# A change to a kernel

A Trainium2 kernel in raw Bass. Each change is traced through the code before it is run; then its result is given, and at the end why.

## The inputs

From the reference program:

~~~python
kernel_name = 'mk_decoder_preln_d2_seqx_r4_6996e3'
~~~

The reference program's inputs, by name, type and shape:

~~~text
x: float32 [32, 128, 256]
ctx_1024: float32 [32, 128, 256]
fside_BxS2_0: float32 [32, 128]
L0_attn_Wq: float32 [256, 256]
L0_attn_bq: float32 [256]
L0_attn_Wk: float32 [256, 256]
L0_attn_bk: float32 [256]
L0_attn_Wv: float32 [256, 256]
L0_attn_bv: float32 [256]
L0_attn_Wo: float32 [256, 256]
L0_attn_bo: float32 [256]
L0_attn_scale: float32 [1]
L0_xattn_Wq_w: float32 [256, 256]
L0_xattn_Wq_b: float32 [256]
L0_xattn_Wk_w: float32 [256, 256]
L0_xattn_Wk_b: float32 [256]
L0_xattn_Wv_w: float32 [256, 256]
L0_xattn_Wv_b: float32 [256]
L0_ffn_router_w: float32 [256, 8]
L0_ffn_router_b: float32 [8]
L0_ffn_expert_w: float32 [8, 256, 256]
L0_ffn_expert_b: float32 [8, 256]
L1_attn_W_qkv: float32 [256, 768]
L1_attn_W_out: float32 [256, 256]
L1_xattn_Wq: float32 [256, 256]
L1_xattn_Wkv: float32 [256, 512]
L1_xattn_Wo: float32 [256, 256]
L1_xattn_q_norm_w: float32 [16]
L1_xattn_k_norm_w: float32 [16]
L1_ffn_clip_x: float32 [1]
L1_ffn_clip_down: float32 [1]
L1_ffn_w_gate: float32 [704, 256]
L1_ffn_w_up: float32 [704, 256]
L1_ffn_w_down: float32 [256, 704]
~~~

## The kernel

This version passes the check below. Parts that the changes do not touch are left out, as marked.

~~~python
import numpy as np
import concourse.bass as bass
from concourse import mybir
from contextlib import ExitStack
F32 = mybir.dt.float32
# ... lines 6 to 11 stand in the diff
B, S, D = 32, 128, 256
P = 128
KC = D // P
H, HD = 16, 16
HG = 4
E = 8
I = 704
IC = -(-I // P)
EPS = 1e-5
RMS_EPS = float(np.finfo(np.float32).eps)
QMAX = 127.0
# ... lines 23 to 28 stand in the diff
    if isinstance(value, int) and value <= 0:
        return
    eng.wait_ge(sem, value)
def pipeline(eng, body, depth, turn=2, count=B):
    last = count + depth - 1
# ... lines 34 to 50 left out
def seq(x, b):
    if isinstance(b, int):
        return x[:, b, :]
    return x[:, bass.ds(b, 1), :].rearrange("p a d -> p (a d)")
# ... lines 55 to 58 left out
class Norm:
    def __init__(self, ctx, nc, name, sem):
# ... lines 61 to 64 left out
        self.mean_done = sem("mean_done")
        self.eps_added = sem("eps_added")
        self.rstd_done = sem("rstd_done")
def norm_statistics(dve, n, k, x, b, par):
    waits(dve, n.rstd_done, b - 1)
    dve.bn_stats(n.stats[:, par, :], seq(x, b))
    dve.drain()
    dve.bn_aggr(n.mean_var[:, par, :], n.stats[:, par, :]).then_inc(n.mean_done, 1)
def norm_rstd(pool, n, k, b, par):
    pool.wait_ge(n.mean_done, b + 1)
    pool.tensor_tensor(n.var_eps[:, par, :], n.mean_var[:, par, 1:2], k.eps[:, 0:1], ALU.add).then_inc(n.eps_added, 1)
# ... lines 76 to 82 stand in the diff
    with ExitStack() as ctx:
        sems = []
        def sb(n, shape, dt=F32):
            return ctx.enter_context(nc.sbuf_tensor(f"{name}_{n}", shape, dt))
        def bank(n):
            return ctx.enter_context(nc.psum_tensor(f"{name}_{n}", [P, 512], F32))
        def sem(n):
            sems.append(ctx.enter_context(nc.semaphore(f"{name}_{n}")))
            return sems[-1]
        split = isinstance(w_in, tuple)
        rotated = rope is not None or batch_rope is not None
        late = batch_rope is not None
# ... lines 95 to 97 left out
        norm = Norm(ctx, nc, name, sem)
        xn = sb("xn", [P, 2, D])
        xn_t = sb("xn_t", [P, 2, KC, S], F32R if x_split else F32)
        if x_split:
            xn_low = sb("xn_low", [P, 2, KC, S], F32R)
            xn_low_done = sem("xn_low_done")
        if ctx_t is not None:
            c_t = sb("c_t", [P, 2, KC, S])
            c_loaded = [sem(f"c_loaded{i}") for i in range(2)]
            if split:
                c_high = sb("c_high", [P, 2, KC, S], F32R)
                c_low = sb("c_low", [P, 2, KC, S], F32R)
                c_high_done, c_low_done = sem("c_high_done"), sem("c_low_done")
        if rotated:
            qk = sb("qk", [P, 2 * D])
            by_cos = sb("by_cos", [P, 2 * D])
            by_sin = sb("by_sin", [P, 2 * D])
            qk_rot = sb("qk_rot", [P, 2 * D])
        if late:
# ... lines 117 to 130 stand in the diff
        o_n = sb("o_n", [P, D])
        o_t = sb("o_t", [P, KC, S])
        if by_position:
# ... lines 134 to 136 left out
        score_banks = [bank(f"scores{i}") for i in range(HG)]
        vm_bank, qk_bank, turn_bank, o_bank = map(bank, ("vm_bank", "qk_bank", "turn_bank", "o_bank"))
        v_p, neg_max_p = vm_bank[:, 0:D], vm_bank[:, D:D + S]
# ... lines 140 to 142 left out
        (v_ready, xn_done, xn_tp_done, xn_t_done, qk_p_done, v_p_done, v_done, qk_done, cos_done,
         sin_done, rot_done, qkt_p_done, qk_t_done, scores_done, max_done, high_done, parts_done,
         max_p_done, max_t_done, shifted, exp_done, zeroed, pv_done, o_wide_done, o_rows_done,
         share_done, o_n_done, o_tp_done, o_t_done, out_p_done, x_biased, x_done) = map(sem, (
# ... lines 147 to 155 left out
        if ctx_t is not None:
            @block.sync
            def _(sp):
                def load(b, par):
                    waits(sp, c_low_done if split else v_p_done, b - 1)
# ... lines 161 to 170 left out
        def _(pe):
            for s, n in loads:
                pe.wait_ge(s, n)
            def turn_x(b, par):
                pe.wait_ge(xn_done, b + 1)
                if late:
                    waits(pe, v_done, b - 1)
                    waits(pe, max_t_done, b - 3)
# ... lines 179 to 187 left out
            def project_qk(b, par):
                pe.wait_ge(xn_t_done, b + 1)
                waits(pe, qk_t_done if not rotated else squared if late else qk_done, b)
# ... lines 191 to 198 left out
                elif split:
# ... lines 200 to 203 left out
                    pe.wait_ge(c_high_done, b + 1)
                    for n, (left, right) in enumerate(((c_high, w_high), (c_high, w_low),
                                                       (c_low, w_high))):
                        if n == 2:
                            pe.wait_ge(c_low_done, b + 1)
# ... lines 209 to 219 left out
            def project_v(b, par):
                waits(pe, v_done, b)
                waits(pe, max_t_done, b - 1)
# ... lines 223 to 234 left out
                last.then_inc(v_p_done, 1)
            def turn_qk(b):
                pe.wait_ge(rot_done, b + 1)
# ... lines 238 to 247 left out
            def scores(b, par):
                waits(pe, exp_done, 4 * b)
                pe.wait_ge(qk_t_done, b + 1)
                for j in range(4):
                    for g in range(HG):
                        c, _, half = head_rows(group_heads(g)[j])
                        strip = slice(32 * g, 32 * g + 32)
                        last = pe.matmul(score_banks[g][:, j * S:(j + 1) * S],
                                         q_t[strip, par, c, :], k_t[strip, par, half, c, :],
                                         start=j == 0, stop=True, skip_group_check=True)
                        if (mask is None or mask_by_dve) and j == 3:
# ... lines 259 to 267 stand in the diff
                    for g in range(HG):
                        c, _, half = head_rows(group_heads(g)[j])
                        strip = slice(32 * g, 32 * g + 32)
                        pe.matmul(score_banks[g][:, j * S:(j + 1) * S],
                                  k_t[strip, par, half, c, :], q_t[strip, par, c, :],
                                  start=j == 0, stop=True, skip_group_check=True)
            def turn_max(b):
                pe.wait_ge(parts_done, b + 1)
                pe.wait_ge(v_done, upto(b + 2))
                if late:
                    pe.wait_ge(xn_t_done, upto(b + 4))
                pe.transpose(neg_max_p, neg_max_parts[:].rearrange("p g r -> p (g r)").bitcast(F32),
# ... lines 280 to 292 stand in the diff
                pe.wait_ge(v_done, b + 1)
                waits(pe, x_done, b)
                for h in range(H):
                    g, j, strip = h % 8 // 2, 2 * (h // 8) + h % 2, 32 * (h % 4)
                    last = pe.matmul(o_bank[strip:strip + 32, h // 4 * S:(h // 4 + 1) * S],
                                     v[:, vbuf, h, :], probs_t[:, g, j, :], start=True, stop=True,
                                     skip_group_check=True)
                    if h >= H - 4:
# ... lines 301 to 344 left out
        def _(dve):
            def head_max(b, g):
                dve.wait_ge(scores_done, 4 * b + g + 1)
# ... lines 348 to 354 left out
                else:
                    dve.tensor_reduce(neg_max[:, g, :],
                                      score_banks[g][:].rearrange("p (j s) -> p j s", j=4),
                                      axis=AX.X, op=ALU.max, negate=True).then_inc(max_done, 1)
# ... lines 359 to 371 left out
            def by_cosines(b, tab):
                dve.wait_ge(qk_done, b + 1)
                waits(dve, rot_done, b)
                cos = tab[:, 0:2 * HD].rearrange("p (a d) -> p a d", a=2)
                dve.tensor_tensor(by_cos[:].rearrange("p (a h d) -> p a h d", a=2, h=H),
                                  qk[:].rearrange("p (a h d) -> p a h d", a=2, h=H),
                                  cos[:, :, None, :].broadcast_to([P, 2, H, HD]),
                                  ALU.mult).then_inc(cos_done, 1)
            def body(t, phase, live):
                par, xp = phase % 2, (phase - XN) % 2
# ... lines 382 to 401 left out
                if live(QK) and late:
                    b = t - QK
                    dve.wait_ge(rms_done, b + 1)
                    dve.wait_ge(turned, b + 1)
                    waits(dve, qkt_p_done, b)
                    dve.tensor_tensor(qk_rot[:].rearrange("p (h d) -> p h d", d=HD),
                                      by_cos[:].rearrange("p (h d) -> p h d", d=HD),
                                      rms[:, :, None].broadcast_to([P, 2 * H, HD]),
                                      ALU.mult).then_inc(rot_done, 1)
# ... lines 411 to 413 left out
                if live(PR) and rotated and not late:
                    b = t - PR
                    dve.wait_ge(qk_p_done, b + 1)
# ... lines 417 to 423 stand in the diff
                    dve.reciprocal(share[:], o_rows[:, :, HD]).then_inc(share_done, 1)
                    dve.wait_ge(share_done, b + 1)
                    waits(dve, o_tp_done, b)
# ... lines 427 to 436 stand in the diff
                if live(XN) and x_split:
                    b = t - XN
                    dve.wait_ge(xn_t_done, b + 1)
                    waits(dve, v_p_done, b - 1)
# ... lines 441 to 454 stand in the diff
                    waits(dve, out_p_done, b)
                    dve.tensor_copy(o_t[:].rearrange("p c t -> p (c t)"), o_tp).then_inc(o_t_done, 1)
                if live(PR) and rotated:
                    b = t - PR
                    dve.wait_ge(sin_done, b + 1)
                    dve.wait_ge(cos_done, b + 1)
                    if not late:
                        waits(dve, qkt_p_done, b)
                        dve.tensor_tensor(qk_rot[:], by_cos[:], by_sin[:], ALU.add).then_inc(rot_done, 1)
                    else:
                        dve.tensor_tensor(by_cos[:], by_cos[:], by_sin[:], ALU.add).then_inc(turned, 1)
                if live(PR) and qkv_bias is not None:
                    b = t - PR
                    dve.wait_ge(v_p_done, b + 1)
# ... lines 469 to 471 left out
                    dve.tensor_tensor(v[:, (phase - PR) % 4, :, 0:HD],
                                      v_p.rearrange("p (h d) -> p h d", d=HD),
                                      qkv_bias[:, 2 * D:3 * D].rearrange("p (h d) -> p h d", d=HD),
                                      ALU.add).then_inc(v_done, 1)
# ... lines 476 to 478 left out
                if live(PV):
# ... lines 480 to 483 left out
                    dve.tensor_tensor(seq(x, b), out_p, seq(x, b), ALU.add).then_inc(x_done, 1)
# ... lines 485 to 489 left out
        def _(act):
# ... lines 491 to 495 left out
            def copy_qk_t(b, par):
                src = turn_bank if rotated else qk_bank
                act.wait_ge(qkt_p_done if rotated else qk_p_done, b + 1)
# ... lines 499 to 505 left out
            def body(t, phase, live):
                xp = (phase - XN) % 2
                if live(QK) and not late:
                    copy_qk_t(t - QK, (phase - QK) % 2)
                if live(XN) and ctx_t is not None and split:
                    b = t - XN
                    act.wait_ge(c_loaded[xp], 8 * (b - xp) + 16)
                    waits(act, v_p_done, b - 1)
                    act.activation(c_high[:, xp, :, :].rearrange("p c t -> p (c t)"),
                                   c_t[:, xp, :, :].rearrange("p c t -> p (c t)"), ACT.Copy
                                   ).then_inc(c_high_done, 1)
                if live(PV):
# ... lines 518 to 520 left out
                    act.activation(o_wide[:], o_bank[:], ACT.Copy).then_inc(o_wide_done, 1)
                if live(XN):
                    b = t - XN
                    act.wait_ge(xn_tp_done, b + 1)
                    waits(act, v_p_done, b - 1)
                    act.activation(xn_t[:, xp, :, :].rearrange("p c t -> p (c t)"), xn_tp,
                                   ACT.Copy).then_inc(xn_t_done, 1)
                if live(PR) and late:
                    b = t - PR
# ... lines 530 to 532 left out
                    act.activation(qk[:], qk_bank[:], ACT.Copy).then_inc(qk_done, 1)
                    waits(act, summed, b)
                    act.activation(squares[:], qk_bank[:], ACT.Square).then_inc(squared, 1)
                if live(SC):
# ... lines 537 to 543 stand in the diff
                    exps(t - SC, 0)
                if live(PV) and not turn_by_dve:
                    b = t - PV
                    act.wait_ge(o_tp_done, b + 1)
                    waits(act, out_p_done, b)
                    act.activation(o_t[:].rearrange("p c t -> p (c t)"), o_tp,
                                   ACT.Copy).then_inc(o_t_done, 1)
# ... lines 551 to 553 left out
                if live(PR) and qkv_bias is None:
                    b = t - PR
                    if isinstance(t, int) and t == PR:
                        act.wait_ge(v_ready, 2)
                    act.wait_ge(v_p_done, b + 1)
                    waits(act, pv_done, 4 * b - 12)
                    act.activation(v[:, (phase - PR) % 4, :, 0:HD],
                                   v_p.rearrange("p (h d) -> p h d", d=HD), ACT.Copy).then_inc(v_done, 1)
# ... lines 562 to 570 stand in the diff
                    pool.tensor_tensor(seq(x, b), seq(x, b), out_bias[:], ALU.add
                                       ).then_inc(x_biased, 1)
                if live(PR) and rotated:
                    b = t - PR
                    pool.wait_ge(qk_done, b + 1)
                    waits(pool, turned if late else rot_done, b)
                    tab = rope if not late else seq(batch_rope, b)
                    sin = tab[:, 2 * HD:4 * HD].rearrange("p (a f d) -> p a f d", a=2, f=2)
                    dst = by_sin[:].rearrange("p (a h f d) -> p a h f d", a=2, h=H, f=2)
                    src = qk[:].rearrange("p (a h f d) -> p a h f d", a=2, h=H, f=2)
                    for f in range(2):
                        last = pool.tensor_tensor(dst[:, :, :, f, :], src[:, :, :, 1 - f, :],
                                                  sin[:, :, f, :][:, :, None, :].broadcast_to(
                                                      [P, 2, H, HD // 2]), ALU.mult)
                    last.then_inc(sin_done, 1)
                if live(SC) and by_position:
                    b = t - SC
                    for g in range(HG):
                        pool.wait_ge(exp_done, 4 * b + g + 1)
                        pool.tensor_tensor(arrived[:, g:g + 1], k.eps[:, 0:1], k.eps[:, 0:1], ALU.add)
                        pool.affine_select(probs_t[:, g, :, :], probs_t[:, g, :, :], [[0, 4], [1, S]],
                                           ALU.is_ge, 0.0, base=0, channel_multiplier=-1
# ... lines 593 to 605 stand in the diff
        blocks.close()
        clear(nc, sems)
def context_attention(nc, name, x, k, w_in, q_bias, k_bias, v_bias, ctx_t, loads,
                      pool_after=None):
    with ExitStack() as ctx:
        sems = []
        def sb(n, shape, dt=F32):
            return ctx.enter_context(nc.sbuf_tensor(f"{name}_{n}", shape, dt))
        def bank(n):
            return ctx.enter_context(nc.psum_tensor(f"{name}_{n}", [P, 512], F32))
        def sem(n):
            sems.append(ctx.enter_context(nc.semaphore(f"{name}_{n}")))
            return sems[-1]
        norm = Norm(ctx, nc, name, sem)
        xn = sb("xn", [P, 2, D])
        xn_t = sb("xn_t", [P, 2, KC, S])
        c_t = sb("c_t", [P, 2, KC, S])
# ... lines 623 to 633 left out
        c_loaded = [sem(f"c_loaded{i}") for i in range(2)]
        (xn_done, xn_tp_done, xn_t_done, q_p_done, k_p_done, v_p_done, v_done, q_t_done, k_t_done,
         scores_done, max_done, exp_done, share_done, pt_p_done, pt_done, out_p_done, x_done) = map(
             sem, ("xn_done", "xn_tp_done", "xn_t_done", "q_p_done", "k_p_done", "v_p_done", "v_done",
# ... lines 638 to 655 left out
        def _(pe):
            for s, n in loads:
                pe.wait_ge(s, n)
            def body(t, phase, live):
# ... lines 660 to 668 left out
                if live(3):
# ... lines 670 to 672 left out
                    pe.transpose(pt_bank[:, 0:S], probs[:, other, :], k.ident[:]).then_inc(pt_p_done, 1)
                if live(2):
# ... lines 675 to 681 left out
                    last.then_inc(scores_done, 1)
                if live(1):
# ... lines 684 to 689 left out
                    last.then_inc(v_p_done, 1)
# ... lines 691 to 714 left out
        def _(dve):
            def body(t, phase, live):
# ... lines 717 to 722 left out
                if live(2):
                    b = t - 2
                    dve.wait_ge(scores_done, b + 1)
# ... lines 726 to 730 left out
                if live(1):
                    b = t - 1
                    dve.wait_ge(v_p_done, b + 1)
                    waits(dve, out_p_done, b - 3)
                    dve.tensor_tensor(v[:, (phase - 1) % 4, :], v_bank[:, 0:D], v_bias[:],
                                      ALU.add).then_inc(v_done, 1)
# ... lines 737 to 742 left out
                if live(1):
                    dve.wait_ge(q_p_done, b + 1)
                    waits(dve, scores_done, b - 1)
# ... lines 746 to 749 left out
                if live(2):
                    b = t - 2
                    dve.wait_ge(exp_done, b + 1)
                    dve.reciprocal(share[:, (phase - 2) % 4, :], total[:, par, :]).then_inc(share_done, 1)
                if live(3):
# ... lines 755 to 757 left out
                    dve.scalar_tensor_tensor(seq(x, b), out_bank[:, 0:D], share[:, (phase - 3) % 4, :],
                                             seq(x, b), ALU.mult, ALU.add).then_inc(x_done, 1)
            pipeline(dve, body, 4, 4)
        @block.scalar
        def _(act):
            def body(t, phase, live):
                par, other = phase % 2, 1 - phase % 2
                if live(1):
# ... lines 766 to 768 left out
                    act.activation(xn_t[:, other, :, :].rearrange("p c t -> p (c t)"),
                                   xn_tp, ACT.Copy).then_inc(xn_t_done, 1)
# ... lines 771 to 778 left out
                if live(1):
                    b = t - 1
                    act.wait_ge(k_p_done, b + 1)
                    waits(act, scores_done, b - 1)
# ... lines 783 to 797 left out
def experts(nc, name, x, k, w_router, router_bias, w_experts, expert_bias, loads,
            pool_after=None):
    with ExitStack() as ctx:
        sems = []
        def sb(n, shape, dt=F32):
            return ctx.enter_context(nc.sbuf_tensor(f"{name}_{n}", shape, dt))
        def bank(n):
            return ctx.enter_context(nc.psum_tensor(f"{name}_{n}", [P, 512], F32))
        def sem(n):
            sems.append(ctx.enter_context(nc.semaphore(f"{name}_{n}")))
            return sems[-1]
        norm = Norm(ctx, nc, name, sem)
# ... lines 810 to 826 left out
        (xn_done, xn_tp_done, xn_t_done, logits_p_done, logits_done, top_done, best_done, max_done,
         exp_done, best_f_done, gate_done, weight_done, weight_tp_done, weight_t_done, pair_done,
         bias_done, added, xn_high_done, xn_low_done) = map(sem, (
# ... lines 830 to 992 left out
UT = U * S
# ... lines 994 to 997 left out
def quantised_ffn(nc, name, x, k, w_gate, w_up, w_down, clips, out, loads):
    with ExitStack() as ctx:
        def sb(n, shape, dt=F32, c=ctx):
            return c.enter_context(nc.sbuf_tensor(f"{name}_{n}", shape, dt))
        def bank(n, c, dt=F32):
            return c.enter_context(nc.psum_tensor(f"{name}_{n}", [P, 2048 // (4 if dt == F32 else 2)], dt))
        def sem(n):
# ... lines 1005 to 1036 left out
        with ExitStack() as part:
# ... lines 1038 to 1043 left out
            scale = dict(gate=gate_scale, up=up_scale, down=down_scale)
# ... lines 1045 to 1092 left out
            def _(act):
                act.activation(exps[:], clips[:], ACT.Exp, scale=-1.0).then_inc(sig_exp, 1)
                for number, n in enumerate(names):
                    act.wait_ge(inverted, number + 1)
                    for c in range(shapes[n][1]):
                        last = act.activation(raw[n][:, c, :], raw[n][:, c, :], ACT.Copy, bias=ROUND,
                                              scale=inverse[n][:, c:c + 1])
# ... lines 1100 to 1123 left out
            def _(dve):
# ... lines 1125 to 1156 left out
                for c in range(KC):
                    dve.tensor_scalar(diagonal[:, c, :], k.ident[:], down_scale[:, c:c + 1], None,
                                      ALU.mult).then_inc(diag_done, 1)
# ... lines 1160 to 1180 left out
        with ExitStack() as part:
# ... lines 1182 to 1188 left out
            (zeroed, scaled, clipped, x_ints_done, x_turned2, x_ints_t_done, gate_done, up_done,
             silu_done, hidden_done, hidden_maxed, h_maxed, h_turned, h_taken, h_spread, sc) = map(
                 sem, ("zeroed", "scaled", "clipped", "x_ints_done", "x_turned2", "x_ints_t_done",
# ... lines 1192 to 1195 left out
            def _(pe):
                def body(t, par, live):
# ... lines 1198 to 1208 left out
                    if live(3):
                        u = t - 3
                        pe.wait_ge(x_ints_t_done, u + 1)
                        for i in range(IC):
                            n = IC * u + i
                            for w_t, banks, freed, done in (
# ... lines 1215 to 1222 left out
                                last.then_inc(done, 1)
# ... lines 1224 to 1226 left out
            def _(act):
                def body(t, par, live):
# ... lines 1229 to 1240 left out
                    if live(2):
# ... lines 1242 to 1244 left out
                        act.activation(x_ints_t[:, par, :, :].rearrange("p c t -> p (c t)"),
                                       turn_bank[:], ACT.Copy).then_inc(x_ints_t_done, 1)
                    if live(3):
                        silus(2, 4)
                    if live(0):
                        act.activation(unit(xn_all, t), unit(xn_all, t), ACT.Copy, bias=ROUND,
                                       scale=act_inverse[:, 0:1]).then_inc(scaled, 1)
# ... lines 1252 to 1265 left out
            def _(dve):
                dve.memset(hidden_max[:], 0.0).then_inc(zeroed, 1)
                dve.wait_ge(zeroed, 1)
                def body(t, par, live):
# ... lines 1270 to 1274 left out
                    if live(3):
                        u = t - 3
                        for i in range(IC):
# ... lines 1278 to 1288 left out
                            dve.scalar_tensor_tensor(dst, up_banks[i % 3][0:r, :],
                                                     up_scale[0:r, i:i + 1], silu[0:r, i % 3, :],
                                                     ALU.mult, ALU.mult).then_inc(hidden_done, 1)
# ... lines 1292 to 1302 left out
                dve.tensor_scalar(act_scale[:, 1:2], max_bank[:, P:P + 1], sig[:, 1:2], 1.0 / QMAX,
                                  ALU.mult, ALU.mult).then_inc(sc, 1)
# ... lines 1305 to 1309 left out
        with ExitStack() as part:
# ... lines 1311 to 1313 left out
            h_scaled, h_clipped, h_ints_done, down_done, addend_done, x_done = map(sem, (
                "h_scaled", "h_clipped", "h_ints_done", "down_done", "addend_done", "x_done"))
            stored = [sem(f"stored{i}") for i in range(UNITS)]
# ... lines 1317 to 1324 left out
            def _(dve):
                def body(t, par, live):
                    if live(0):
                        for r, lo, hi in parts:
                            h = hidden_part(t, r, lo, hi)
                            dve.tensor_scalar(h, h, act_inverse[0:r, 1:2], ROUND,
                                              ALU.mult, ALU.add).then_inc(h_scaled, 1)
# ... lines 1332 to 1337 left out
                    if live(1):
                        u = t - 1
                        for s in range(U):
# ... lines 1341 to 1343 left out
                            dve.tensor_tensor(addend[:, s, :], out_banks[s][:, 0:D], down_row[:],
                                              ALU.mult).then_inc(addend_done, 1)
# ... lines 1346 to 1359 left out
            def _(pe):
                def body(t, par, live):
                    pe.wait_ge(h_ints_done, 2 * t + 2)
                    for s in range(U):
                        waits(pe, addend_done, U * (t - 1) + s + 1)
                        for i in range(IC):
                            at = i * UT + s * S
# ... lines 1367 to 1389 left out
def decoder(nc, a, out):
    with ExitStack() as ctx:
        def sb(n, shape, dt=F32, c=ctx):
            return c.enter_context(nc.sbuf_tensor(n, shape, dt))
        def sem(n):
# ... lines 1395 to 1424 stand in the diff
            for n, shape in (("L0_attn_w_in", [P, KC, 3 * D]), ("L0_attn_w_out", [P, KC, D]),
                             ("L0_xattn_w_in", [P, KC, 3 * D]), ("L0_router", [P, KC, E]),
                             ("L0_experts", [P, KC, E * D]), ("L1_attn_w_in", [P, KC, 3 * D]),
                             ("L1_attn_w_out", [P, KC, D]), ("L1_xattn_w_in", [P, KC, 3 * D]),
                             ("L1_xattn_w_out", [P, KC, D])):
                weights[n] = big(f"{n}_sb", shape)
                loaded[n] = (sem(f"{n}_loaded"), 16)
# ... lines 1432 to 1439 left out
            for n in ("L0_attn_w_in", "L0_experts", "L1_xattn_w_in"):
                high[n] = big(f"{n}_high", list(weights[n].shape), F32R)
                low[n] = big(f"{n}_low", list(weights[n].shape), F32R)
                halved[n] = sem(f"{n}_halved")
# ... lines 1444 to 1451 left out
            with ExitStack() as part:
                scale = sb("l0_scale", [P, 1], F32, part)
# ... lines 1454 to 1460 left out
                small = [sem(f"small{i}") for i in range(10)]
                sin_angle, cos_angle, sin_done, chain = map(sem, ("sin_angle", "cos_angle",
# ... lines 1463 to 1475 left out
                row_loads = [sem(f"row{i}") for i in range(4)]
# ... lines 1477 to 1504 left out
                def _(dve):
                    steps = [0]
                    def step(instruction):
                        steps[0] += 1
                        instruction.then_inc(chain, 1)
                        dve.wait_ge(chain, steps[0])
# ... lines 1511 to 1523 stand in the diff
                    dve.tensor_scalar(norm_w[:, 1, :], norm_w[:, 1, :], HD ** 0.5, None, ALU.mult)
                    step(dve.tensor_tensor(angle[:], pos[:, :, None].broadcast_to([P, B, HD // 2]),
                                           table["freq"][:, None, :].broadcast_to([P, B, HD // 2]), ALU.mult))
                    step(dve.tensor_scalar(turns[:], angle[:], 1.0 / TWO_PI, ROUND, ALU.mult, ALU.add))
                    step(dve.tensor_scalar(turns[:], turns[:], -ROUND, None, ALU.add))
                    for part_of in PI_PARTS:
                        step(dve.scalar_tensor_tensor(angle[:], turns[:], -part_of, angle[:],
                                                      ALU.mult, ALU.add))
# ... lines 1532 to 1544 left out
                    half = HD // 2
                    for which in range(2):
                        for f in range(2):
                            w = norm_w[:, which, f * half:(f + 1) * half]
                            v = norm_w[:, which, (1 - f) * half:(2 - f) * half]
                            at = which * HD + f * half
                            dve.tensor_tensor(l1_rope[:, :, at:at + half], cosine[:],
                                              w[:, None, :].broadcast_to([P, B, half]), ALU.mult)
                            last = dve.tensor_tensor(
                                l1_rope[:, :, 2 * HD + at:2 * HD + at + half],
                                (minus_sine, sine)[f][:],
                                v[:, None, :].broadcast_to([P, B, half]), ALU.mult)
                    last.then_inc(k.constants_done, 1)
            w = weights
# ... lines 1559 to 1565 stand in the diff
            context_attention(nc, "l0x", x, k, w["L0_xattn_w_in"], l0_xattn_bq, l0_xattn_bk,
                              rows_of["L0_xattn_bv"], a["ctx_t"], [loaded["L0_xattn_w_in"]],
                              pool_after=lambda pool: halve(pool, "L0_experts", [1]))
            experts(nc, "l0f", x, k, w["L0_router"], rows_of["L0_router_b"], (high["L0_experts"], low["L0_experts"]),
                    expert_bias, [loaded["L0_router"], (halved["L0_experts"], 2 * KC)],
                    pool_after=lambda pool: halve(pool, "L1_xattn_w_in", range(KC)))
            heads_attention(nc, "l1a", x, k, w["L1_attn_w_in"], w["L1_attn_w_out"], mask=window, keep=table["keep"],
                            scale=HD ** -0.5, loads=[loaded["L1_attn_w_in"], loaded["L1_attn_w_out"]])
# ... lines 1574 to 1578 left out
PI_PARTS = [6.28125, float(np.float32(0.0019350051879882812)),
            float(TWO_PI - 6.28125 - np.float32(0.0019350051879882812))]
PI_BELOW = float(np.nextafter(np.float32(np.pi), np.float32(0)))
def constants():
    half = HD // 2
    freq = (10000.0 ** (-np.arange(0, HD, 2, dtype=np.float32) / np.float32(HD))).astype(np.float32)
    angle = (np.arange(S, dtype=np.float32)[:, None] * freq).astype(np.float32).astype(np.float64)
    cos, sin = np.cos(angle), np.sin(angle)
    rope = np.concatenate([cos, cos, cos, cos, -sin, sin, -sin, sin], 1).astype(np.float32)
# ... lines 1588 to 1597 stand in the diff
    import concourse.bacc as _bacc
    from concourse import mybir as _mybir
    from concourse.bass_utils import run_bass_kernel_spmd as _run
    i = {n: _np.asarray(v) for n, v in inputs.items()}
    order = _np.arange(D).reshape(H, HD // 2, 2).transpose(0, 2, 1).reshape(D)
# ... lines 1603 to 1637 left out
~~~

## The check

Each version is built for the chip and then run in the instruction-level simulator with its race detector on. The run must end, and the outputs must be finite and agree with the reference within bounds. A version can fail by a data race, a semaphore race, a deadlock, NaN or inf, wrong values, a read of memory that it has not written, or a refusal by the build. The simulator fills memory that was never written with NaN and refuses most reads of bytes that still belong to an earlier tile.

## Change 1, to the kernel above

~~~diff
--- before.py
+++ after.py
@@ -6,6 +6,7 @@
 BF16 = mybir.dt.bfloat16
 F32R = mybir.dt.float32r
 U32 = mybir.dt.uint32
+I32 = mybir.dt.int32
 ALU = mybir.AluOpType
 ACT = mybir.ActivationFunctionType
 AX = mybir.AxisListType
@@ -23,6 +24,8 @@
 ROUND = 1.5 * 2.0 ** 23
 TWO_PI = 2.0 * np.pi
 NEG = -1e30
+ROOT_GUESS = float(0x5F3759DF)
+ROOT_STEPS = 11
 def rows(c):
     return min(P, I - c * P)
 def waits(eng, sem, value):
@@ -76,7 +79,7 @@
     pool.wait_ge(n.eps_added, b + 1)
     pool.tensor_tensor(n.rstd[:, par, :], n.var_eps[:, par, :], k.minus_half[:, 0:1],
                        ALU.pow).then_inc(n.rstd_done, 1)
-def heads_attention(nc, name, x, k, w_in, w_out, qkv_bias=None, out_bias=None, mask=None,
+def heads_attention(nc, name, x, k, w_in, w_out, qkv_bias=None, out_bias=None, mask=None, mask_from=(0, 0),
                     keep=None, mask_by_dve=False, rope=None, batch_rope=None, ctx_t=None, scale=1.0,
                     loads=(), x_arrives={}, pool_after=None):
     XN, PR, QK, SC, PV = 1, 2, 3, 4, 5
@@ -117,14 +120,18 @@
             squares = sb("squares", [P, 2 * D])
             sum_sq = sb("sum_sq", [P, 2 * H])
             rms = sb("rms", [P, 2 * H])
-            squared, summed, rms_eps, rms_done, turned = map(
-                sem, ("squared", "summed", "rms_eps", "rms_done", "turned"))
+            mean_sq = sb("mean_sq", [P, 2 * H])
+            half_sq = sb("half_sq", [P, 2 * H])
+            root = sb("root", [P, 2, 2 * H])
+            product = sb("product", [P, 2, 2 * H])
+            squared, summed, root_step, rms_done, turned = map(
+                sem, ("squared", "summed", "root_step", "rms_done", "turned"))
         q_t = sb("q_t", [P, 2, KC, S])
         k_t = sb("k_t", [P, 2, 2, KC, S])
         v = sb("v", [P, 4, H, 2 * HD])
         neg_max = sb("neg_max", [P, HG, 4])
         neg_max_parts = sb("neg_max_parts", [P, HG, 2 * HD], F32R)
-        neg_max_t = sb("neg_max_t", [P, S], F32R)
+        neg_max_t = sb("neg_max_t", [P, 2, S], F32R)
         probs_t = sb("probs_t", [P, HG, 4, S])
         o_wide = sb("o_wide", [P, 4 * S])
         share = sb("share", [P, H])
@@ -259,9 +266,15 @@
                             last.then_inc(scores_done, 1)
                 if mask is not None and not mask_by_dve:
                     for g in range(HG):
-                        pe.matmul(score_banks[g][:], k.ident_bf[:],
-                                  mask[:, None, :].broadcast_to([P, 4, S]), start=False, stop=True,
-                                  skip_group_check=True).then_inc(scores_done, 1)
+                        for half in (1, 0):
+                            a = (g + half) % 2
+                            part, lo = slice(64 * a, 64 * a + 64), mask_from[half]
+                            out = score_banks[g][64 * half:64 * half + 64, :].rearrange(
+                                "p (j s) -> p j s", j=4)
+                            last = pe.matmul(out[:, :, lo:S], k.ident_bf[part, part],
+                                             mask[part, a ^ half, None, lo:S].broadcast_to([64, 4, S - lo]),
+                                             start=False, stop=True, skip_group_check=True)
+                        last.then_inc(scores_done, 1)
             def scores_turned(b, par):
                 pe.wait_ge(max_done, 4 * b + 4)
                 for j in range(4):
@@ -280,13 +293,13 @@
                              k.ident[:]).then_inc(max_p_done, 1)
             def add_max(b):
                 pe.wait_ge(max_t_done, b + 1)
-                for j in range(4):
+                for j in range(2):
                     for g in range(HG):
                         strip = slice(32 * g, 32 * g + 32)
-                        last = pe.matmul(score_banks[g][:, j * S:(j + 1) * S], k.pick[strip, j, :],
-                                         neg_max_t[strip, :], start=False, stop=True,
-                                         skip_group_check=True)
-                        if j == 3:
+                        last = pe.matmul(score_banks[g][:, 2 * j * S:2 * (j + 1) * S],
+                                         k.pick[strip, j, :], neg_max_t[strip, :, :],
+                                         start=False, stop=True, skip_group_check=True)
+                        if j == 1:
                             last.then_inc(shifted, 1)
             def weighted_values(b, vbuf):
                 pe.wait_ge(exp_done if mask is None else zeroed, 4 * b + 4)
@@ -417,7 +430,6 @@
                     waits(dve, sin_done, b)
                     dve.tensor_tensor(qk[:], qk_bank[:], qkv_bias[:, 0:2 * D],
                                       ALU.add).then_inc(qk_done, 1)
-                    by_cosines(b, rope)
                 if live(PV):
                     b = t - PV
                     dve.wait_ge(o_rows_done, b + 1)
@@ -427,10 +439,12 @@
                     dve.tensor_tensor(o_n[:].rearrange("p (h d) -> p h d", d=HD), o_rows[:, :, 0:HD],
                                       share[:, :, None].broadcast_to([P, H, HD]), ALU.mult
                                       ).then_inc(o_n_done, 1)
+                if live(PR) and rotated and not late:
+                    by_cosines(t - PR, rope)
                 if live(PR) and late:
                     b = t - PR
                     dve.wait_ge(squared, b + 1)
-                    waits(dve, rms_done, b)
+                    waits(dve, root_step, ROOT_STEPS * b - ROOT_STEPS + 1)
                     dve.tensor_reduce(sum_sq[:], squares[:].rearrange("p (h d) -> p h d", d=HD),
                                       axis=AX.X, op=ALU.add).then_inc(summed, 1)
                     by_cosines(b, seq(batch_rope, b))
@@ -441,14 +455,6 @@
                     dve.tensor_tensor(xn_low[:, xp, :, :].rearrange("p c t -> p (c t)"), xn_tp,
                                       xn_t[:, xp, :, :].rearrange("p c t -> p (c t)").bitcast(F32),
                                       ALU.subtract).then_inc(xn_low_done, 1)
-                if live(XN) and split and late:
-                    b = t - XN
-                    dve.wait_ge(c_high_done, b + 1)
-                    waits(dve, v_p_done, b - 1)
-                    dve.tensor_tensor(c_low[:, xp, :, :].rearrange("p c t -> p (c t)"),
-                                      c_t[:, xp, :, :].rearrange("p c t -> p (c t)"),
-                                      c_high[:, xp, :, :].rearrange("p c t -> p (c t)").bitcast(F32),
-                                      ALU.subtract).then_inc(c_low_done, 1)
                 if live(PV) and turn_by_dve:
                     b = t - PV
                     dve.wait_ge(o_tp_done, b + 1)
@@ -537,7 +543,9 @@
                     b = t - SC
                     act.wait_ge(max_p_done, b + 1)
                     waits(act, shifted, 4 * b)
-                    act.activation(neg_max_t[:], neg_max_p, ACT.Copy).then_inc(max_t_done, 1)
+                    for j, kept in enumerate((k.even_parts, k.odd_parts)):
+                        last = act.activation(neg_max_t[:, j, :], neg_max_p, ACT.Copy, scale=kept)
+                    last.then_inc(max_t_done, 1)
                 if live(QK) and late:
                     copy_qk_t(t - QK, (phase - QK) % 2)
                 if live(SC):
@@ -562,9 +570,43 @@
             pipeline(act, body, PV + 1, 4)
         @block.gpsimd
         def _(pool):
+            def inverse_root(b):
+                done = ROOT_STEPS * b
+                pool.wait_ge(summed, b + 1)
+                pool.tensor_scalar(mean_sq[:], sum_sq[:], HD * RMS_EPS, None, ALU.add
+                                   ).then_inc(root_step, 1)
+                pool.wait_ge(root_step, done + 1)
+                pool.tensor_scalar(root[:, 1, :].bitcast(I32), mean_sq[:].bitcast(I32), -0.5, ROOT_GUESS,
+                                   ALU.mult, ALU.add).then_inc(root_step, 1)
+                pool.tensor_scalar(half_sq[:], mean_sq[:], -0.5, None, ALU.mult).then_inc(root_step, 1)
+                at = done + 3
+                for i in range(3):
+                    was = root[:, (i + 1) % 2, :]
+                    pool.wait_ge(root_step, at)
+                    pool.tensor_tensor(product[:, 0, :], was, half_sq[:], ALU.mult).then_inc(root_step, 1)
+                    pool.wait_ge(root_step, at + 1)
+                    pool.tensor_tensor(product[:, 1, :], product[:, 0, :], was, ALU.mult
+                                       ).then_inc(root_step, 1)
+                    pool.wait_ge(root_step, at + 2)
+                    at += 3
+                    if i < 2:
+                        pool.scalar_tensor_tensor(root[:, i % 2, :], product[:, 1, :], 1.5, was,
+                                                  ALU.add, ALU.mult).then_inc(root_step, 1)
+                    else:
+                        waits(pool, rot_done, b)
+                        pool.scalar_tensor_tensor(rms[:], product[:, 1, :], 1.5, was,
+                                                  ALU.add, ALU.mult).then_inc(rms_done, 1)
             def body(t, phase, live):
                 if live(0):
                     norm_rstd(pool, norm, k, t, phase % 2)
+                if live(XN) and split and late:
+                    b = t - XN
+                    pool.wait_ge(c_high_done, b + 1)
+                    waits(pool, v_p_done, b - 1)
+                    pool.tensor_tensor(c_low[:, (phase - XN) % 2, :, :].rearrange("p c t -> p (c t)"),
+                                      c_t[:, (phase - XN) % 2, :, :].rearrange("p c t -> p (c t)"),
+                                      c_high[:, (phase - XN) % 2, :, :].rearrange("p c t -> p (c t)").bitcast(F32),
+                                      ALU.subtract).then_inc(c_low_done, 1)
                 if live(XN) and out_bias is not None:
                     b = t - XN
                     pool.wait_ge(xn_done, b + 1)
@@ -593,13 +635,7 @@
                                            ).then_inc(zeroed, 1)
                 if live(PR) and late:
                     b = t - PR
-                    pool.wait_ge(summed, b + 1)
-                    pool.tensor_tensor(sum_sq[:], sum_sq[:], k.rms_eps[:], ALU.add
-                                       ).then_inc(rms_eps, 1)
-                    pool.wait_ge(rms_eps, b + 1)
-                    waits(pool, rot_done, b)
-                    pool.tensor_tensor(rms[:], sum_sq[:], k.minus_half[:, 0:2 * H],
-                                       ALU.pow).then_inc(rms_done, 1)
+                    inverse_root(b)
             pipeline(pool, body, PV + 1, 4)
             if pool_after is not None:
                 pool_after(pool)
@@ -1395,30 +1431,29 @@
             return ctx.enter_context(nc.semaphore(n))
         x = sb("x_all", [P, B, D])
         k = Constants()
-        at, widths = 0, (("ident", P), ("causal", S), ("window", S), ("even_rows", 1),
-                         ("odd_rows", 1), ("iota", E), ("l0_rope", 4 * HD), ("freq", HD // 2), ("pick", 4),
+        at, widths = 0, (("ident", P), ("causal", 2 * S), ("window", 2 * S), ("even_rows", 1),
+                         ("odd_rows", 1), ("iota", E), ("l0_rope", 4 * HD), ("freq", HD // 2), ("pick", 2), ("even_parts", 1), ("odd_parts", 1),
                          ("keep", S))
         tables = sb("tables", [P, sum(w for _, w in widths)])
         table = {}
         for n, w in widths:
             table[n] = tables[:, at:at + w]
             at += w
-        k.ident, k.even_rows, k.odd_rows, k.iota = (
-            table[n] for n in ("ident", "even_rows", "odd_rows", "iota"))
+        k.ident, k.even_rows, k.odd_rows, k.iota, k.even_parts, k.odd_parts = (
+            table[n] for n in ("ident", "even_rows", "odd_rows", "iota", "even_parts", "odd_parts"))
         k.ident_bf = sb("ident_bf", [P, P], BF16)
-        k.pick = sb("pick", [P, 4, S], F32R)
+        k.pick = sb("pick", [P, 2, S], F32R)
         k.ones = sb("ones", [P, P])
         k.minus_half = sb("minus_half", [P, 2 * H])
         k.eps = sb("eps", [P, 1])
-        k.rms_eps = sb("rms_eps", [P, 2 * H])
         clips = sb("clips", [P, 2])
         x_loaded = [sem("x_loaded0"), sem("x_loaded1")]
         k.constants_done = sem("constants_done")
         with ExitStack() as early:
             def big(n, shape, dt=F32):
                 return sb(n, shape, dt, early)
-            causal = big("causal", [P, S], BF16)
-            window = big("window", [P, S], BF16)
+            causal = big("causal", [P, 2, S], BF16)
+            window = big("window", [P, 2, S], BF16)
             l0_rope = table["l0_rope"]
             l1_rope = big("l1_rope", [P, B, 4 * HD])
             weights, loaded = {}, {}
@@ -1511,13 +1546,12 @@
                     dve.memset(k.ones[:], 1.0)
                     dve.memset(k.minus_half[:], -0.5)
                     dve.memset(k.eps[:], EPS)
-                    dve.memset(k.rms_eps[:], HD * RMS_EPS)
                     for s in small[0:5]:
                         dve.wait_ge(s, 16)
                     dve.tensor_copy(k.ident_bf[:], k.ident[:])
-                    dve.tensor_copy(k.pick[:], table["pick"][:, :, None].broadcast_to([P, 4, S]))
-                    dve.tensor_copy(causal[:], table["causal"])
-                    dve.tensor_copy(window[:], table["window"])
+                    dve.tensor_copy(k.pick[:], table["pick"][:, :, None].broadcast_to([P, 2, S]))
+                    dve.tensor_copy(causal[:], table["causal"].rearrange("p (a s) -> p a s", a=2))
+                    dve.tensor_copy(window[:], table["window"].rearrange("p (a s) -> p a s", a=2))
                     for lo in (0, 2 * HD):
                         dve.tensor_scalar(l0_rope[:, lo:lo + HD], l0_rope[:, lo:lo + HD], scale[:],
                                           None, ALU.mult)
@@ -1559,7 +1593,7 @@
             heads_attention(nc, "l0a", x, k, (high["L0_attn_w_in"], low["L0_attn_w_in"]),
                             w["L0_attn_w_out"],
                             qkv_bias=rows_of["L0_attn_bias"], out_bias=rows_of["L0_attn_bo"],
-                            mask=causal, rope=l0_rope,
+                            mask=causal, mask_from=(0, S // 2), rope=l0_rope,
                             loads=[(halved["L0_attn_w_in"], 2 * KC), loaded["L0_attn_w_out"]],
                             x_arrives={0: x_loaded[0], 4: x_loaded[1]},
                             pool_after=lambda pool: halve(pool, "L0_experts", [0]))
@@ -1588,10 +1622,12 @@
     q, key = np.arange(S)[:, None], np.arange(S)[None, :]
     odd = (np.arange(P) // HD % 2).astype(np.float32)[:, None]
     return {"tables": np.concatenate([
-        np.eye(P), np.where(key > q, NEG, 0.0), np.where((key > q) | (key <= q - 64), NEG, 0.0),
+        np.eye(P), *(np.where((key > at) | (key <= at - width), NEG, 0.0)
+                     for width in (S, 64) for at in (q, (q + S // 2) % S)),
         1 - odd, odd, np.broadcast_to(np.arange(E), (P, E)), rope,
         np.broadcast_to(freq, (P, half)),
-        np.isin(np.arange(P)[:, None] % (2 * HD) - np.arange(4), (0, 4)),
+        np.isin(np.arange(P)[:, None] % (2 * HD) - 2 * np.arange(2), (0, 1, 4, 5)),
+        1 - np.arange(P)[:, None] % 2, np.arange(P)[:, None] % 2,
         np.where((key.T > q.T) | (key.T <= q.T - 64), 0.0, 2.0)], 1).astype(np.float32)}
 def kernel(**inputs):
     import numpy as _np
~~~

### Trace

**1. Hunks in order.**
- Names: `I32`, `ROOT_GUESS`, `ROOT_STEPS = 11`, argument `mask_from`.
- Late tiles: `mean_sq`, `half_sq`, `root`, `product`; semaphore `root_step` replaces `rms_eps`.
- `neg_max_t` becomes [P, 2, S].
- `scores`: each bank's mask matmul becomes two 64x64 matmuls.
- `add_max`: 8 matmuls of 256 columns replace 16 of 128.
- DVE: `by_cosines` moves past the PV block; the `sum_sq` guard moves to `root_step`; the `c_low` subtraction leaves.
- ACT: two scaled copies fill `neg_max_t`.
- Pool: `inverse_root` replaces `pow`; `c_low` arrives.
- Tables: masks 2*S wide, `pick` 2, new `even_parts` and `odd_parts`; `k.rms_eps` goes.

**2. Mask values.** Host plane 0 holds query `q`, and plane 1 holds `(q + 64) % 128`. The part is a = (g+half)%2.
- g=0, half=1: a=1, plane `a ^ half` = 0, rows 64..127 are queries 64..127, into output partitions 64..127.
- g=1, half=1: a=0, plane 1, rows 0..63 hold queries 64..127, into the same output partitions.
- g=1, half=0: a=1, plane 1, rows 64..127 hold queries 0..63.

`k.ident_bf[part, part]` is a 64x64 identity. With `mask_from=(0, 64)`, upper queries skip keys 0..63, which causality always allows. The window call keeps (0,0). For width S the clause `key <= at - S` is never true. Output and moving operand are both [64, 4, S-lo], at most 512 columns. Values agree.

**3. Do the two row tiles collide in one bank?** The pair writes partitions 64..127 and then 0..63, hence different quadrants. The Trainium skill's PSUM page reports the error for different row tiles of one tiling mode in one bank and quadrant, but also quotes a stricter vendor warning about row tiles sharing a bank. The row halves run 1,0 / 0,1 / 1,0 / 0,1. Against the scores: j=3 for g=0 uses rows 0..31, and the first mask matmul uses rows 64..127 in bank 0. Between them stand g=2 and g=3 on rows 64..127. For g=3 (rows 96..127), earlier mask matmuls on that half come between. No same-quadrant overlap appears between the two mask matmuls of one bank, but the scores write all four quadrants, and the vendor wording leaves some risk.

**4. `scores_done`.** Only half=0 increments, once per g, so 4 per batch as before. The Trainium skill's TensorE page states that matmuls complete in program order, so the increment covers half=1 too. Accumulation bits: `start=j == 0` clears the bank on four quadrants, j=1..3 set their columns, and the masks add.

**5. Maximum shift.** Old pick j took strip rows j and j+4. New pick 0 takes rows 0,1,4,5, and pick 1 takes 2,3,6,7. Plane 0 of `neg_max_t` keeps even rows and plane 1 keeps odd rows. Block 2j gets rows 2j and 2j+4; block 2j+1 gets 2j+1 and 2j+5. These are the correct high and low parts. Columns `2*j*S:2*(j+1)*S` number 256, as does [32, 2, 128]. A 2-D output with a 3-D moving operand already appeared in the old mask matmul. `shifted` rises at j==1 for four g: 4 per batch, matching `4 * b`.

**6. Two ACT copies, one increment.** Both follow the waits on `max_p_done` and `shifted`. ACT is strict FIFO, so the second's completion covers the first. An AP scale with `ACT.Copy` also occurs in `scale=inverse[n][:, c:c + 1]`. Who writes `even_parts`? The table DMA does, and DVE waits `small[0:5]` before later supplying `parts_done`, PE's `max_p_done` chain and so ACT. Multiplying by 0 needs finite rows; the old pick already multiplied unused rows by zero without NaN.

**7. `by_cosines` moved.** Could the PV waits before it depend on it? In the non-late call only the rotation sum waits `cos_done`, and that sum already stood after the PV block. It still waits `qk_done` b+1 and `rot_done` b, which guard `qk` and `by_cos`. No new cycle.

**8. `root_step` count.** Mean: 1; guess and half: 3; i=0: 4,5,6; i=1: 7,8,9; i=2: 10,11, with the last operation on `rms_done`. The total is 11. Waits are done+1, then 3,4,5, 6,7,8, 9,10,11. DVE at b=1 waits 1, at b=2 waits 12, at b=31 waits 331: each is exactly the prior batch's read of `sum_sq`. At b=0 the value is -10 and is skipped. Guess and half may both be in flight, but nobody waits for value 2.

**9. Reuse between batches.** The final operation of b-1 reads `root[:, 1, :]` and `product[:, 1, :]` and increments only `rms_done`. Does b's guess overwrite too early? Pool waits `summed` b+1. DVE in the same tick first runs its QK block for batch b-1, waiting `rms_done` >= b, and only then reduces b. That closes it. `rms` itself is guarded by `waits(pool, rot_done, b)`, met by DVE's QK block of that tick, which needs Pool's previous tick only.

**10. Arithmetic.** int32 bits times -0.5 plus 0x5F3759DF, in fp32, is off by some tens of bit units, harmless for a guess. Newton: `half_sq` = -x/2, `product` 1 = -xy²/2, plus 1.5, times y. Three steps reach about fp32 accuracy. The epsilon is still HD*RMS_EPS. All operands are in SBUF; the Trainium skill does not say whether Pool accepts a scalar-tensor-tensor, which remains a small legality risk.

**11. `c_low` on Pool.** It waits `c_high_done` b+1 and `v_p_done` b-1, as DVE did. SP's reload waits `c_low_done`; PE's third product waits it too. A cycle? ACT issues `c_high` first in its tick, needing `c_loaded` and earlier projections; Pool runs `norm_rstd` before it. `rms_done` for the preceding batch came in Pool's previous tick, so ACT's earlier copies can finish. The waits removed from DVE guarded only `c_low` in the printed lines; `xn_low` keeps its own.

**12. Tables and space.** Host order matches `widths`: pick, even, odd, keep. Growth is 1024 (tables) - 1024 (pick) + 512 (masks) + 512 (`neg_max_t`) + 768 (late) - 128 = 1664 bytes per partition; the total cannot be formed.

**13. Weighing.** No fault was found. The riskiest new accesses are the 64-row mask tiles in a shared bank, closed by `score_banks[g][64 * half:64 * half + 64, :]` giving disjoint quadrants, and the reuse of `root`, closed by DVE's `rms_done` wait. The forecast is a pass, with residual risk in build rules.

Verdict before the run: it passes the check (chance of passing: 80 in 100).

### Result

The version was refused by the build.

~~~text
ValueError: I-10227: Engine Pool is invalid for TensorScalarPtr instruction. Must be DVE. A scalar_tensor_tensor runs only on the Vector engine (DVE), and the compiler refuses the program. Use nc.vector.scalar_tensor_tensor
  line 639, in _: pipeline(pool, body, PV + 1, 4)
  line 40, in pipeline: body(t, t % turn, lambda s, t=t: 0 <= t - s < count)
  line 638, in body: inverse_root(b)
  line 593, in inverse_root: pool.scalar_tensor_tensor(root[:, i % 2, :], product[:, 1, :], 1.5, was,
~~~

## Trying a fix

The message names Pool and a TensorScalarPtr built by `pool.scalar_tensor_tensor(root[:, i % 2, :], ...)`, which only DVE may run. Step 10 left this open as a small risk. The change brought in two such calls in `inverse_root`: the named one for i = 0 and 1, and the `rms` one for i = 2, which would be refused next. The other printed `scalar_tensor_tensor` calls are on `dve`. The repair must compute (product + 1.5) * was with instructions that Pool takes: an in-place `tensor_scalar` add, a wait, then a `tensor_tensor` multiply. The extra increment makes 3 + 4 + 4 + 3 = 14 steps, so `ROOT_STEPS` and `at` must follow. Moving the calls to DVE would add engine crossings in every Newton step.

~~~diff
--- before.py
+++ after.py
@@ -26,5 +26,5 @@
 NEG = -1e30
 ROOT_GUESS = float(0x5F3759DF)
-ROOT_STEPS = 11
+ROOT_STEPS = 14
 def rows(c):
     return min(P, I - c * P)
@@ -589,12 +589,15 @@
                                        ).then_inc(root_step, 1)
                     pool.wait_ge(root_step, at + 2)
-                    at += 3
+                    pool.tensor_scalar(product[:, 1, :], product[:, 1, :], 1.5, None, ALU.add
+                                       ).then_inc(root_step, 1)
+                    pool.wait_ge(root_step, at + 3)
+                    at += 4
                     if i < 2:
-                        pool.scalar_tensor_tensor(root[:, i % 2, :], product[:, 1, :], 1.5, was,
-                                                  ALU.add, ALU.mult).then_inc(root_step, 1)
+                        pool.tensor_tensor(root[:, i % 2, :], product[:, 1, :], was, ALU.mult
+                                           ).then_inc(root_step, 1)
                     else:
                         waits(pool, rot_done, b)
-                        pool.scalar_tensor_tensor(rms[:], product[:, 1, :], 1.5, was,
-                                                  ALU.add, ALU.mult).then_inc(rms_done, 1)
+                        pool.tensor_tensor(rms[:], product[:, 1, :], was, ALU.mult
+                                           ).then_inc(rms_done, 1)
             def body(t, phase, live):
                 if live(0):
~~~

Both refused calls become forms that `inverse_root` already uses on Pool. The waits run 3 to 6, 7 to 10 and 11 to 14, and DVE's guard becomes 14b - 13, still the read of `sum_sq` in the prior batch. No tile is added. The remaining risk is what the refusal hid: the int32 guess on Pool, the rounding, the 64-row mask tiles and the space total. A pass is more likely than not. Chance of passing: 77 in 100.

The patched version passed the check.

The patched version passed, so the refusal is cured for the check, and the rest of change 1 is kept. It was not run on a chip. Each Newton step pays one more instruction and one more wait on Pool. The forecast's "Both refused calls" is inexact: the build refused the first and never reached the `rms` one. The pass shows that the 14 steps, the int32 guess and the mask tiles hold together.

## Why change 1 failed

The rule comes from the build's message: a `scalar_tensor_tensor` belongs to the Vector engine, wherever its operands lie. Before the change no printed Pool call broke it. Pool formed `rms` with a `tensor_tensor` of `ALU.pow`, and the printed `scalar_tensor_tensor` calls stood on `dve`. Data, counts and operand shapes play no part in the refusal.

On a chip. The build refuses this version, so no program exists and nothing reaches a chip.

The trace in hindsight. The forecast was wrong. Step 10 reached the deciding place and let it go as "a small legality risk". Step 13 then folded it into "residual risk in build rules" and named the mask tiles and the reuse of `root` as the riskiest accesses. That the operands lie in SBUF was noted beside the doubt, but it does not make the operation legal on Pool.

The printed kernel gave a warning, though no proof. Every `scalar_tensor_tensor` printed there stands on DVE, as in `dve.scalar_tensor_tensor(seq(x, b), out_bank[:, 0:D]`, while Pool's printed compute calls before the change are `tensor_tensor` and `affine_select`. With the engine rule known, the call alone decides the case.

The recounts hold for the version as traced: 11 steps on `root_step`, the waits 1, 12 and 331, and 1664 bytes of growth. The patched version keeps the mask, `add_max`, `neg_max_t` and `c_low` changes, so the row-tile risk left open in step 3 did not fail the check, nor did the approximate guess of step 10.

To carry over. When a change puts arithmetic on Pool, check each operation against that engine's own instruction set as well as its operands' memory: `scalar_tensor_tensor` is refused there, and must be issued on DVE or split into operations that Pool takes. An operation that the kernel used only on DVE until then deserves that check before any semaphore count.
